# A change to a kernel

A Trainium2 kernel in Tile for eight cores. Each change is traced through the code before it is run; then its result is given, and at the end why.

## The inputs

From the reference program:

~~~python
kernel_name = 'mk_flamingo_gated_d1_seqx_r2_3d3e7c'
~~~

The reference program's inputs, by name, type and shape, before any split over the cores:

~~~text
x: bfloat16 [8, 224, 1024]
ctx_2048: bfloat16 [8, 750, 1024]
g_xattn: bfloat16 [1]
g_ffn: bfloat16 [1]
L0_xattn_Wq: bfloat16 [1024, 1024]
L0_xattn_Wk: bfloat16 [1024, 1024]
L0_xattn_Wv: bfloat16 [1024, 1024]
L0_ffn_w1: bfloat16 [2816, 1024]
L0_ffn_w2: bfloat16 [2816, 1024]
L0_ffn_w3: bfloat16 [1024, 2816]
~~~

## The kernel

This version passes the check below.

~~~python
import math
from concourse import bass, mybir
from concourse.masks import make_identity
F32 = mybir.dt.float32
BF = mybir.dt.bfloat16
ALU = mybir.AluOpType
ACT = mybir.ActivationFunctionType
AX = mybir.AxisListType
ET = mybir.EngineType
GROUPS = [list(range(8))]
CORES = ("core_a", "core_b", "hbm")
def input_shard_spec():
    return {
        "x": (CORES, None, None),
        "ctx_2048": (CORES, None, None),
        "L0_xattn_Wq": (None, CORES),
        "L0_xattn_Wk": (None, CORES),
        "L0_xattn_Wv": (None, CORES),
        "L0_ffn_w1": (None, CORES),
        "L0_ffn_w2": (None, CORES),
        "L0_ffn_w3": (CORES, None),
    }
D = 1024
T = 224
M = 750
H = 32
NT = 22
QT = (0, 96)
NEARLY = 3
def kernel(tc, ins, outs):
    nc = tc.nc
    with tc.manual_schedule(engines={ET.PE, ET.Activation, ET.DVE, ET.SP, ET.Pool}):
        _body(tc, nc, ins, outs[0])
def _body(tc, nc, ins, out):
    x, ctx = ins["x"], ins["ctx_2048"]
    wg = [nc.dram_tensor(f"wg{i}", [8, 128, NT * 128], BF) for i in range(3)]
    def hold(inst, on):
        tc.add_manual_dep(
            inst.ins, on.ins.name,
            mybir.DependencyInfo(mybir.DependencyClass.Sync, mybir.DependencyReason.DATA), reason="order",
        )
    def copy(eng, o, i):
        if eng is nc.scalar:
            return nc.scalar.copy(out=o, in_=i)
        return eng.tensor_copy(out=o, in_=i)
    from contextlib import ExitStack
    es = ExitStack()
    with es:
        keep = es.enter_context(tc.sbuf_pool(name="keep", bufs=1))
        ident = keep.tile([128, 128], BF, name="ident")
        xt = keep.tile([128, 2, D], BF, name="xt")
        x1 = keep.tile([128, 2, D], F32, name="x1")
        xnT = keep.tile([128, 8, T], BF, name="xnT")
        gates = keep.tile([128, 2], F32, name="gates")
        sums = keep.tile([128, 2, H], F32, name="sums")
        st1 = keep.tile([128, 2, 2, 6], F32, name="st1")
        st2 = keep.tile([128, 2, 8, 6], F32, name="st2")
        blk = keep.tile([128, 128], BF, name="blk")
        cst = keep.tile([128, 3], F32, name="cst")
        ones_c = keep.tile([128, 128], F32, name="ones_c")
        th = keep.tile([128, 3, 2], F32, name="th")
        wc_early = [[keep.tile([128, 8, 256], BF, name=f"we{c}_{i}") for i in range(2)] for c in range(NEARLY)]
        ps_ctx = tc.psum_pool(name="ps", bufs=1)
        ps = ps_ctx.__enter__()
        att_ctx = tc.sbuf_pool(name="att", bufs=1)
        att = att_ctx.__enter__()
        ctxT = att.tile([128, 8, 768], BF, name="ctxT")
        wKa = att.tile([128, 8, 512], BF, name="wKa")
        wKb = att.tile([128, 8, 512], BF, name="wKb")
        wQ = att.tile([128, 8, D], BF, name="wQ")
        wV = att.tile([128, 8, D], BF, name="wV")
        kT = att.tile([128, 8, 768], BF, name="kT")
        qT = att.tile([128, 8, T], BF, name="qT")
        vA = att.tile([128, 6, H, 33], BF, name="vA")
        wraw = [att.tile([128, 8, 128], BF, name=f"wraw{i}") for i in range(3)]
        wTa = att.tile([128, 512], BF, name="wTa")
        wTb = att.tile([128, 512], BF, name="wTb")
        wTq = att.tile([128, D], BF, name="wTq")
        wTv = att.tile([128, D], BF, name="wTv")
        fr = [att.tile([128, NT, 128], BF, name=f"fr{i}") for i in range(3)]
        wT = fr
        g2 = att.tile([128, 2], BF, name="g2")
        ld_ctx = tc.sbuf_pool(name="ld", bufs=1)
        ld = ld_ctx.__enter__()
        cn = ld.tile([128, 6, D], BF, name="cn")
        wkv = ins["L0_xattn_Wk"][:, :].rearrange("(t p) d -> p t d", p=128)
        c3 = ctx[0, 0:640, :].rearrange("(t p) d -> p t d", p=128)
        nc.sync.dma_start(out=wraw[0][:, 0:4, :], in_=wkv[:, 0:4, :])
        nc.sync.dma_start(out=cn[:, 0:2, :], in_=c3[:, 0:2, :])
        nc.sync.dma_start(out=cn[:, 2:4, :], in_=c3[:, 2:4, :])
        nc.sync.dma_start(out=cn[:, 4, :], in_=c3[:, 4, :])
        nc.sync.dma_start(out=cn[0:110, 5, :], in_=ctx[0, 640:750, :])
        nc.sync.dma_start(out=wraw[0][:, 4:8, :], in_=wkv[:, 4:8, :])
        make_identity(nc, ident[:])
        nc.scalar.preload_act_table_set("natural_log_exp_and_others")
        nc.vector.memset(blk[:], 0.0)
        for i in range(4):
            nc.vector.memset(blk[32 * i : 32 * i + 32, 32 * i : 32 * i + 32], 1.0 / 32)
        for i, v in enumerate((1e-5, 1e-6, 0.0)):
            nc.vector.memset(cst[:, i : i + 1], v)
        nc.vector.memset(ones_c[:], 1.0)
        nc.vector.memset(ctxT[:, :, M:768], 0.0)
        nc.vector.memset(kT[:, :, M:768], 0.0)
        nc.vector.memset(vA[:, :, :, 32:33], 1.0)
        def transposes(src_list, kp=128):
            p = ps.tile([128, 8, 128], BF, name="tp", tag="pj", bufs=3)
            for j, s in enumerate(src_list):
                nc.tensor.transpose(p[:, j, 0:kp], s, ident[0:kp, 0:kp])
            return p
        def kv_evac(eng, dst, p, n):
            return copy(
                eng, dst.rearrange("p (s c) -> p s c", s=2), p[:, 0:n, :].rearrange("p t (c s) -> p s (t c)", s=2)
            )
        p = transposes([wraw[0][:, j, :] for j in range(4)])
        ev_a = kv_evac(nc.vector, wTa[:], p, 4)
        def tctx(t, eng):
            kp = 128 if t < 5 else 110
            p = transposes([cn[0:kp, t, 128 * j : 128 * j + 128] for j in range(8)], kp)
            copy(eng, ctxT[:, :, 128 * t : 128 * t + kp], p[:, :, 0:kp])
        for t in range(5):
            tctx(t, nc.scalar if t % 2 == 0 else nc.vector)
        p = transposes([wraw[0][:, 4 + j, :] for j in range(4)])
        ev_b = kv_evac(nc.vector, wTb[:], p, 4)
        tctx(5, nc.scalar)
        h = nc.sync.dma_start(out=wraw[1][:], in_=ins["L0_xattn_Wq"][:, :].rearrange("(t p) d -> p t d", p=128))
        hold(h, ev_a)
        nc.sync.dma_start(out=xt[:, 0, :], in_=x[0, 0:128, :])
        nc.sync.dma_start(out=xt[:, 1, :], in_=x[0, 96:224, :])
        nc.sync.dma_start(out=g2[:, 0:1], in_=ins["g_xattn"][None, :].to_broadcast([128, 1]))
        nc.sync.dma_start(out=g2[:, 1:2], in_=ins["g_ffn"][None, :].to_broadcast([128, 1]))
        cc_ctx = tc.collective(replica_groups=GROUPS, shared_outs=[wKa[:], wKb[:], wQ[:], wV[:]], sems=4)
        cc = cc_ctx.__enter__()
        def bcast(i, dst, src):
            inc = cc.remote_dma_broadcast_einops(dst[:], src[:], remote_sem=cc.sems[i], repeat="R p f -> S p R f")
            cc.wait_inc(cc.sems[i], inc, acquire=[dst[:]])
        bcast(0, wKa, wTa)
        bcast(1, wKb, wTb)
        wk = None
        state = dict(n=0, t=10.5)
        queue = []
        def later(lag, fn):
            queue.append((state["n"] + lag, len(queue), fn))
        def flush():
            due = sorted([q for q in queue if q[0] <= state["n"]], key=lambda q: q[:2])
            for q in due:
                queue.remove(q)
            for q in due:
                q[2]()
        mk = {}
        def kv_of(g):
            if g < 4:
                return (wKa if g < 2 else wKb), 128 * (g % 2), 256
            return wV, 128 * (g - 4), 512
        def norm_tail(raw, sq, dst, n, key):
            def f1():
                p2 = ps.tile([128, 512], F32, name="p2", tag="pj", bufs=3)
                nc.tensor.matmul(p2[:, 0:n], lhsT=blk[:], rhs=sq, start=True, stop=True)
                r = wk.tile([128, 375], F32, name="rr", tag="rr", bufs=2)
                nc.scalar.activation(out=r[:, 0:n], in_=p2[:, 0:n], func=ACT.Ln, bias=cst[:, 1:2])
                nc.scalar.activation(out=r[:, 0:n], in_=r[:, 0:n], func=ACT.Exp, scale=-0.5)
                def f2():
                    nc.vector.tensor_tensor(out=dst, in0=raw, in1=r[:, 0:n], op=ALU.mult)
                    mk[key] = state["t"] + 0.6
                later(1, f2)
            later(1, f1)
        def K(g, hf):
            w, o, _ = kv_of(g)
            c0 = 375 * hf
            p = ps.tile([128, 512], F32, name="pp", tag="pj", bufs=3)
            for dt in range(8):
                nc.tensor.matmul(
                    p[:, 0:375], lhsT=w[:, dt, o : o + 128], rhs=ctxT[:, dt, c0 : c0 + 375], start=dt == 0, stop=dt == 7
                )
            raw = wk.tile([128, 375], BF, name="raw", tag="raw", bufs=4)
            nc.vector.tensor_copy(out=raw[:], in_=p[:, 0:375])
            sq = wk.tile([128, 375], BF, name="sq", tag="sq", bufs=4)
            nc.vector.tensor_tensor(out=sq[:], in0=raw[:], in1=raw[:], op=ALU.mult)
            norm_tail(raw[:], sq[:], kT[:, g, c0 : c0 + 375], 375, ("k", g, hf))
        def Q(g):
            p = ps.tile([128, 512], F32, name="pq", tag="pj", bufs=3)
            for dt in range(8):
                nc.tensor.matmul(
                    p[:, 0:T], lhsT=wQ[:, dt, 128 * g : 128 * g + 128], rhs=xnT[:, dt, :], start=dt == 0, stop=dt == 7
                )
            raw = wk.tile([128, 375], BF, name="qraw", tag="raw", bufs=4)
            nc.vector.tensor_copy(out=raw[:, 0:T], in_=p[:, 0:T])
            sq = wk.tile([128, 375], BF, name="qsq", tag="sq", bufs=4)
            nc.vector.tensor_tensor(out=sq[:, 0:T], in0=raw[:, 0:T], in1=raw[:, 0:T], op=ALU.mult)
            norm_tail(raw[:, 0:T], sq[:, 0:T], qT[:, g, :], T, ("q", g))
        def V(j, k2):
            w, _, s = kv_of(2 * j)
            o = s + 256 * (j - 2 if j >= 2 else 0)
            for kt in (2 * k2, 2 * k2 + 1):
                p = ps.tile([128, 512], F32, name="pv", tag="pj", bufs=3)
                for dt in range(8):
                    nc.tensor.matmul(
                        p[:, 0:256], lhsT=ctxT[:, dt, 128 * kt : 128 * kt + 128], rhs=w[:, dt, o : o + 256],
                        start=dt == 0, stop=dt == 7,
                    )
                nc.vector.tensor_copy(
                    out=vA[:, kt, 8 * j : 8 * j + 8, 0:32], in_=p[:, 0:256].rearrange("p (h c) -> p h c", c=32)
                )
            mk[("v", j, k2)] = state["t"] + 2.5
        Ps = {}
        def S(g, kp):
            if kp == 0:
                Ps[g] = wk.tile([128, 4, 6, T], BF, name="P", tag="P", bufs=3)
            s = ps.tile([128, 4, 512], F32, name="s", tag="s", bufs=1)
            for j in range(2):
                kt = 2 * kp + j
                for i in range(4):
                    nc.tensor.matmul(
                        s[:, i, T * j : T * j + T],
                        lhsT=kT[32 * i : 32 * i + 32, g, 128 * kt : 128 * kt + 128],
                        rhs=qT[32 * i : 32 * i + 32, g, :],
                        start=True, stop=True, tile_position=(32 * i, 0),
                    )
            nc.scalar.activation(
                out=Ps[g][:, :, 2 * kp : 2 * kp + 2, :].rearrange("p i t q -> p i (t q)"),
                in_=s[:, :, 0 : 2 * T], func=ACT.Exp, scale=32.0**-0.5,
            )
        def AV(g):
            P = Ps[g]
            o = ps.tile([128, 2, 4, 64], F32, name="o", tag="av", bufs=1)
            for q in range(2):
                for i in range(4):
                    for kt in range(6):
                        kp = 128 if kt < 5 else 110
                        nc.tensor.matmul(
                            o[:, q, i, 0:33],
                            lhsT=P[0:kp, i, kt, QT[q] : QT[q] + 128],
                            rhs=vA[0:kp, kt, 4 * g + i, :],
                            start=kt == 0, stop=kt == 5,
                        )
            def epi():
                sm = sums[:, :, 4 * g : 4 * g + 4]
                nc.vector.tensor_copy(out=sm, in_=o[:, :, :, 32])
                rg = wk.tile([128, 2, 4], F32, name="rg", tag="rg", bufs=2)
                nc.vector.reciprocal(out=rg[:], in_=sm)
                nc.vector.tensor_scalar(out=rg[:], in0=rg[:], scalar1=gates[:, 0:1], scalar2=None, op0=ALU.mult)
                tmp = wk.tile([128, 2, 4, 32], F32, name="tmp", tag="tmp", bufs=2)
                nc.vector.tensor_tensor(
                    out=tmp[:], in0=o[:, :, :, 0:32], in1=rg[:].unsqueeze(3).to_broadcast([128, 2, 4, 32]), op=ALU.mult
                )
                nc.vector.tensor_tensor(
                    out=x1[:, :, 128 * g : 128 * g + 128],
                    in0=tmp[:].rearrange("p q i c -> p q (i c)"),
                    in1=xt[:, :, 128 * g : 128 * g + 128], op=ALU.add,
                )
                for q in range(2):
                    nc.vector.bn_stats(out=st2[:, q, g, :], in_=x1[:, q, 128 * g : 128 * g + 128])
            if g == 7:
                epi()
            else:
                later(1, epi)
        def ln_stats(src, stats, pool):
            mv = pool.tile([128, 2, 2], F32, name="mv", tag="mv", bufs=1)
            rs = pool.tile([128, 2], F32, name="rs", tag="rs", bufs=1)
            xn = pool.tile([128, 2, D], BF, name="xn", tag="xn", bufs=1)
            for q in range(2):
                nc.vector.bn_aggr(out=mv[:, q, :], in_=stats[:, q, :, :].rearrange("p a b -> p (a b)"))
            nc.scalar.activation(out=rs[:], in_=mv[:, :, 1], func=ACT.Ln, bias=cst[:, 0:1])
            nc.scalar.activation(out=rs[:], in_=rs[:], func=ACT.Exp, scale=-0.5)
            for q in range(2):
                nc.vector.tensor_scalar(
                    out=xn[:, q, :], in0=src[:, q, :], scalar1=mv[:, q, 0:1], scalar2=rs[:, q : q + 1],
                    op0=ALU.subtract, op1=ALU.mult,
                )
            return xn
        def ln_T(xn, q):
            o0, c0 = ((0, 0), (32, 128))[q]
            p = transposes([xn[:, q, 128 * j : 128 * j + 128] for j in range(8)])
            copy((nc.vector, nc.scalar)[q], xnT[:, :, c0 : c0 + 128 - o0], p[:, :, o0:128])
        def tq():
            p = transposes([wraw[1][:, j, :] for j in range(8)])
            copy(nc.scalar, wTq[:], p[:].rearrange("p t o -> p (t o)"))
            bcast(2, wQ, wTq)
            for i, nm in enumerate(["L0_ffn_w1", "L0_ffn_w2"]):
                h = nc.sync.dma_start(out=fr[i][:], in_=ins[nm][:, :].rearrange("(t p) d -> p t d", p=128))
                if i == 0:
                    hold(h, cc.triggers[2])
            nc.sync.dma_start(out=fr[2][:], in_=ins["L0_ffn_w3"][:, :].rearrange("p (t h) -> p t h", h=128))
            nc.sync.dma_start(out=wraw[2][:], in_=ins["L0_xattn_Wv"][:, :].rearrange("(t p) d -> p t d", p=128))
        def gate():
            ge = att.tile([128, 2], F32, name="ge")
            nc.scalar.activation(out=ge[:], in_=g2[:], func=ACT.Exp, scale=2.0)
            nc.vector.tensor_scalar(out=ge[:], in0=ge[:], scalar1=1.0, scalar2=None, op0=ALU.add)
            nc.vector.reciprocal(out=ge[:], in_=ge[:])
            nc.vector.tensor_scalar(out=gates[:], in0=ge[:], scalar1=-2.0, scalar2=1.0, op0=ALU.mult, op1=ALU.add)
        lnx = {}
        def ln1():
            for q in range(2):
                for c in range(2):
                    nc.vector.bn_stats(out=st1[:, q, c, :], in_=xt[:, q, 512 * c : 512 * c + 512])
            lnx["xn"] = ln_stats(xt, st1, wk)
            gate()
        def tx():
            ln_T(lnx["xn"], 0)
            ln_T(lnx["xn"], 1)
        def tv():
            p = transposes([wraw[2][:, j, :] for j in range(8)])
            kv_evac(nc.vector, wTv[:], p, 8)
            bcast(3, wV, wTv)
            cc_ctx.__exit__(None, None, None)
        def fT(i, t0):
            n = min(8, NT - t0)
            p = transposes([fr[i][:, t0 + k, :] for k in range(n)])
            copy(nc.vector, wT[i][:, t0 : t0 + n, :], p[:, 0:n, :])
        def gsum():
            part = att.tile([128, 8], F32, name="part")
            nc.vector.memset(part[:, 6:8], 0.0)
            for i in range(3):
                for c in range(2):
                    junk = wk.tile([128, 11, 128], BF, name="junk", tag="qa", bufs=1)
                    nc.scalar.activation(
                        out=junk[:], in_=fr[i][:, 11 * c : 11 * c + 11, :], func=ACT.Abs,
                        accum_out=part[:, 2 * i + c : 2 * i + c + 1],
                    )
            def g1():
                pg = ps.tile([128, 512], F32, name="pg", tag="pj", bufs=3)
                nc.tensor.matmul(pg[0:1, 0:8], lhsT=ones_c[:, 0:1], rhs=part[:], start=True, stop=True)
                gp = keep.tile([1, 8], F32, name="gp")
                nc.vector.tensor_copy(out=gp[:], in_=pg[0:1, 0:8])
                gall = keep.tile([1, 8, 8], F32, name="gall")
                with tc.collective(replica_groups=GROUPS, shared_outs=[gall[:]], sems=1, stream="g") as c2:
                    inc = c2.remote_dma_broadcast_einops(
                        gall[:], gp[:], remote_sem=c2.sems[0], repeat="R p f -> S p R f"
                    )
                    c2.wait_inc(c2.sems[0], inc, acquire=[gall[:]])
                def g2_():
                    gs = keep.tile([1, 4], F32, name="gs")
                    nc.vector.tensor_reduce(out=gs[:], in_=gall[:].rearrange("p r (f c) -> p f r c", c=2), axis=AX.XY, op=ALU.add)
                    pg2 = ps.tile([128, 512], F32, name="pg2", tag="pj", bufs=3)
                    nc.tensor.matmul(pg2[:, 0:4], lhsT=ones_c[0:1, :], rhs=gs[:], start=True, stop=True)
                    gsb = keep.tile([128, 3], F32, name="gsb")
                    nc.vector.tensor_scalar(
                        out=gsb[:], in0=pg2[:, 0:3], scalar1=1.0 / (2816 * 1024), scalar2=1e-8, op0=ALU.mult, op1=ALU.add
                    )
                    for s, v in ((0, 0.5), (1, -0.5)):
                        nc.vector.tensor_scalar(out=th[:, :, s], in0=gsb[:], scalar1=v, scalar2=None, op0=ALU.mult)
                later(3, g2_)
            later(2, g1)
        fcc = {}
        def quant(i, c):
            v = wT[i][:, 11 * c : 11 * c + 11, :]
            a = wk.tile([128, 11, 128], BF, name="qa", tag="qa", bufs=1)
            nc.vector.tensor_scalar(out=a[:], in0=v, scalar1=th[:, i, 1:2], scalar2=None, op0=ALU.is_lt)
            nc.vector.tensor_scalar(out=v, in0=v, scalar1=th[:, i, 0:1], scalar2=None, op0=ALU.is_gt)
            nc.vector.tensor_tensor(out=v, in0=v, in1=a[:], op=ALU.subtract)
            if c == 1:
                if not fcc:
                    fcc["ctx"] = tc.collective(replica_groups=GROUPS, shared_outs=[w[:] for w in wg], sems=3, stream="g")
                    fcc["cc"] = fcc["ctx"].__enter__()
                c3_ = fcc["cc"]
                inc = c3_.remote_dma_broadcast_einops(
                    wg[i][:, :, :], wT[i][:].rearrange("p t f -> p (t f)"), remote_sem=c3_.sems[i], repeat="R p f -> S R p f"
                )
                c3_.wait_inc(c3_.sems[i], inc, acquire=[wg[i][:, :, :]])
                if i == 2:
                    fcc["ctx"].__exit__(None, None, None)
                if i == 1:
                    for cq in range(NEARLY):
                        load_w12(wc_early[cq], cq)
        def load_w12(tiles, c):
            for i in range(2):
                nc.sync.dma_start(
                    out=tiles[i][:], in_=wg[i][:, :, 256 * c : 256 * c + 256].rearrange("r p f -> p r f")
                )
        ld_ctx.__exit__(None, None, None)
        wk_ctx = tc.sbuf_pool(name="wk", bufs=1, reuse_waits="tile")
        wk = wk_ctx.__enter__()
        Kc, Qc, Vc = 1.54, 0.92, 2.1
        heavy = [("K", 0, 0), ("K", 0, 1), ("V", 0, 0), ("V", 0, 1), ("V", 0, 2), ("K", 1, 0), ("K", 1, 1),
                 ("Q", 0), ("Q", 1)]
        heavy += [("V", 1, 0), ("V", 1, 1), ("V", 1, 2)]
        for g in (2, 3, 4, 5):
            heavy += [("K", g, 0), ("K", g, 1), ("Q", g)]
        heavy += [("V", 2, 0), ("V", 2, 1), ("V", 2, 2)]
        for g in (6, 7):
            heavy += [("K", g, 0), ("K", g, 1), ("Q", g)]
        heavy += [("V", 3, 0), ("V", 3, 1), ("V", 3, 2)]
        timed = [(12.5, tq, 0.55), (15.5, ln1, 0), (17.5, tx, 1.1)]
        timed += [(30.0, gsum, 0)]
        timed += [(31.0, tv, 0.55)]
        for i in range(3):
            for t0 in (0, 8, 16):
                timed.append((31.5 + 1.5 * (3 * i + t0 / 8), lambda i=i, t0=t0: fT(i, t0), 0.5))
        for i in range(3):
            for c in range(2):
                timed.append((46.0 + 2.5 * (2 * i + c), lambda i=i, c=c: quant(i, c), 0))
        timed.sort(key=lambda z: z[0])
        sq = [(g, kp) for g in range(8) for kp in range(3)]
        avq = list(range(8))
        exp_done = {}
        last_s = [-10.0]
        def run_light():
            t = state["t"]
            while timed and timed[0][0] <= t:
                _, fn, c = timed.pop(0)
                fn()
                state["t"] += c
            t = state["t"]
            if avq:
                g = avq[0]
                if (g, 2) in exp_done and exp_done[(g, 2)] <= t and mk.get(("v", g // 2, 2), 1e9) <= t:
                    AV(g)
                    avq.pop(0)
                    state["t"] += 1.35
            t = state["t"]
            if sq and t >= last_s[0] + 1.95:
                g, kp = sq[0]
                ok = all(mk.get(k, 1e9) <= t for k in (("k", g, 0), ("k", g, 1), ("q", g)))
                ok = ok and (kp > 0 or g < 3 or g - 3 not in avq)
                if ok:
                    S(g, kp)
                    sq.pop(0)
                    last_s[0] = t
                    state["t"] += 0.45
                    exp_done[(g, kp)] = t + 2.6
        for u in heavy:
            if u[0] == "K":
                K(u[1], u[2])
                c = Kc
            elif u[0] == "Q":
                Q(u[1])
                c = Qc
            else:
                V(u[1], u[2])
                c = Vc
            state["t"] += c
            state["n"] += 1
            flush()
            run_light()
        guard = 0
        while queue or sq or avq or timed:
            state["n"] += 1
            state["t"] += 0.5
            flush()
            run_light()
            guard += 1
            assert guard < 500
        xn2 = ln_stats(x1, st2, wk)
        ln_T(xn2, 0)
        ln_T(xn2, 1)
        wk_ctx.__exit__(None, None, None)
        att_ctx.__exit__(None, None, None)
        ps_ctx.__exit__(None, None, None)
        fp = es.enter_context(tc.sbuf_pool(name="ffn", bufs=1, reuse_waits="tile"))
        ps2 = es.enter_context(tc.psum_pool(name="ps2", bufs=1, reuse_waits="tile"))
        hT = fp.tile([128, NT, T], BF, name="hT")
        w3 = fp.tile([128, 8, NT, 128], BF, name="w3")
        wts = dict(enumerate(wc_early))
        for c in range(NEARLY, 11):
            wts[c] = [fp.tile([128, 8, 256], BF, name=f"wc{i}", tag=f"wc{i}", bufs=4) for i in range(2)]
            load_w12(wts[c], c)
            for c2 in ([0, 1, 2, 3] if c == NEARLY else [c]):
                nc.sync.dma_start(
                    out=w3[:, :, 2 * c2 : 2 * c2 + 2, :].rearrange("p r t d -> p r (t d)"),
                    in_=wg[2][:, :, 256 * c2 : 256 * c2 + 256].rearrange("r p f -> p r f"),
                )
        def up(t):
            w = wts[t // 2]
            o = 128 * (t % 2)
            u = ps2.tile([128, 2, T], F32, name="u", tag="u", bufs=4)
            for i in range(2):
                for dt in range(8):
                    nc.tensor.matmul(
                        u[:, i, :], lhsT=w[i][:, dt, o : o + 128], rhs=xnT[:, dt, :], start=dt == 0, stop=dt == 7
                    )
            sg = fp.tile([128, T], F32, name="sg", tag="sg", bufs=3)
            nc.scalar.activation(out=sg[:], in_=u[:, 0, :], func=ACT.Sigmoid)
            nc.vector.tensor_tensor(out=hT[:, t, :], in0=sg[:], in1=u[:, 1, :], op=ALU.mult)
        for t in range(NT):
            up(t)
        gat = [fp.tile([128, 8, 512], BF, name=f"gat{i}") for i in range(4)]
        with tc.collective(replica_groups=GROUPS, shared_outs=[g[:] for g in gat], sems=4) as cc:
            for dc in range(2):
                for q in range(2):
                    i = 2 * dc + q
                    y = ps2.tile([128, 512], F32, name="y", tag="y", bufs=4)
                    for t in range(NT):
                        nc.tensor.matmul(
                            y[:], lhsT=hT[:, t, QT[q] : QT[q] + 128], rhs=w3[:, 4 * dc : 4 * dc + 4, t, :],
                            start=t == 0, stop=t == NT - 1,
                        )
                    obc = fp.tile([128, 512], BF, name="obc", tag=f"obc{i}")
                    nc.vector.scalar_tensor_tensor(
                        out=obc[:], in0=y[:], scalar=gates[:, 1:2],
                        in1=x1[:, q, 512 * dc : 512 * dc + 512], op0=ALU.mult, op1=ALU.add,
                    )
                    inc = cc.remote_dma_broadcast_einops(
                        gat[i][:], obc[:], remote_sem=cc.sems[i], repeat="R p f -> S p R f",
                    )
                    cc.wait_inc(cc.sems[i], inc, acquire=[gat[i][:]])
                    r0, o0 = ((0, 0), (32, 128))[q]
                    nc.sync.dma_start(
                        out=out[:, o0 : o0 + 128 - r0, 512 * dc : 512 * dc + 512].rearrange("b t d -> t b d"),
                        in_=gat[i][r0:128, :, :],
                    )
~~~

## The check

Each version is built for the chip and then run in the instruction-level simulator with its race detector on. The run must end, and the outputs must be finite and agree with the reference within bounds. A version can fail by a data race, a semaphore race, a deadlock, NaN or inf, wrong values, a read of memory that it has not written, or a refusal by the build. The simulator fills memory that was never written with NaN and refuses most reads of bytes that still belong to an earlier tile. Tile gives a tile its slot at its first write; tiles of one tag take their slots in the order in which the code first writes them, while other ready work may be reordered; a deadlock over slots is found when the kernel is built.

## Change 1, to the kernel above

~~~diff
--- before.py
+++ after.py
@@ -27,6 +27,7 @@
 NT = 22
 QT = (0, 96)
 NEARLY = 3
+TG = (38.0, 42.0, 46.0)
 def kernel(tc, ins, outs):
     nc = tc.nc
     with tc.manual_schedule(engines={ET.PE, ET.Activation, ET.DVE, ET.SP, ET.Pool}):
@@ -306,16 +307,15 @@
             n = min(8, NT - t0)
             p = transposes([fr[i][:, t0 + k, :] for k in range(n)])
             copy(nc.vector, wT[i][:, t0 : t0 + n, :], p[:, 0:n, :])
-        def gsum():
-            part = att.tile([128, 8], F32, name="part")
-            nc.vector.memset(part[:, 6:8], 0.0)
-            for i in range(3):
-                for c in range(2):
-                    junk = wk.tile([128, 11, 128], BF, name="junk", tag="qa", bufs=1)
-                    nc.scalar.activation(
-                        out=junk[:], in_=fr[i][:, 11 * c : 11 * c + 11, :], func=ACT.Abs,
-                        accum_out=part[:, 2 * i + c : 2 * i + c + 1],
-                    )
+        part = att.tile([128, 8], F32, name="part")
+        nc.vector.memset(part[:, 6:8], 0.0)
+        def gsum(i, c):
+            junk = wk.tile([128, 11, 128], BF, name="junk", tag="qa", bufs=1)
+            nc.scalar.activation(
+                out=junk[:], in_=fr[i][:, 11 * c : 11 * c + 11, :], func=ACT.Abs,
+                accum_out=part[:, 2 * i + c : 2 * i + c + 1],
+            )
+        def gx():
             def g1():
                 pg = ps.tile([128, 512], F32, name="pg", tag="pj", bufs=3)
                 nc.tensor.matmul(pg[0:1, 0:8], lhsT=ones_c[:, 0:1], rhs=part[:], start=True, stop=True)
@@ -380,14 +380,17 @@
             heavy += [("K", g, 0), ("K", g, 1), ("Q", g)]
         heavy += [("V", 3, 0), ("V", 3, 1), ("V", 3, 2)]
         timed = [(12.5, tq, 0.55), (15.5, ln1, 0), (17.5, tx, 1.1)]
-        timed += [(30.0, gsum, 0)]
-        timed += [(31.0, tv, 0.55)]
+        for i in range(3):
+            for c in range(2):
+                timed.append((TG[i] + 2.0 * c, lambda i=i, c=c: gsum(i, c), 0))
+        timed += [(TG[2] + 3.0, gx, 0)]
+        timed += [(TG[2] + 3.5, tv, 0.55)]
         for i in range(3):
             for t0 in (0, 8, 16):
-                timed.append((31.5 + 1.5 * (3 * i + t0 / 8), lambda i=i, t0=t0: fT(i, t0), 0.5))
+                timed.append((TG[i] + 1.5 * (t0 / 8) + 2.5, lambda i=i, t0=t0: fT(i, t0), 0.5))
         for i in range(3):
             for c in range(2):
-                timed.append((46.0 + 2.5 * (2 * i + c), lambda i=i, c=c: quant(i, c), 0))
+                timed.append((TG[2] + 12.0 + 2.5 * (2 * i + c), lambda i=i, c=c: quant(i, c), 0))
         timed.sort(key=lambda z: z[0])
         sq = [(g, kp) for g in range(8) for kp in range(3)]
         avq = list(range(8))
@@ -418,6 +421,7 @@
                     state["t"] += 0.45
                     exp_done[(g, kp)] = t + 2.6
         for u in heavy:
+            state["n"] += 1
             if u[0] == "K":
                 K(u[1], u[2])
                 c = Kc
@@ -428,7 +432,6 @@
                 V(u[1], u[2])
                 c = Vc
             state["t"] += c
-            state["n"] += 1
             flush()
             run_light()
         guard = 0
~~~

### Trace

1. The diff, hunk by hunk.
 - `TG = (38.0, 42.0, 46.0)`: new schedule constants.
 - `gsum`: `part` and its memset move to setup; `gsum(i, c)` now does one Abs pass over half of `fr[i]` (tag `qa`, one slot). `gx` holds the rest: `g1`, and inside it `g2_`.
 - `timed`: six gsum entries, gx at 49.0, tv at 49.5, fT at TG[i]+2.5, +4.0 and +5.5, quant from 58.0 in steps of 2.5. This touches `fr`/`wT`, `wTv`, `wV`, `th` and `wg`.
 - Heavy loop: `state["n"] += 1` moves ahead of the unit, which changes when `later` closures come due.

2. `part`: it is allocated from `att`, and DVE zeroes columns 6:8. ACT's `accum_out=part[:, 2 * i + c ...]` writes columns 0 to 5. With all six gsum calls issued before gx, the matmul in `g1` reads eight written columns. Their times are 38, 40, 42, 44, 46 and 48, all below 49. This closes.

3. Can fT overwrite `fr` before gsum reads it, given `wT = fr`? For each i, gsum(i,1) is at TG[i]+2.0 and fT(i,0) at TG[i]+2.5, and the sorted list issues them in that order. Tile orders the write after the read. This closes.

4. Moving `n`: formerly `later(1, f1)` in K was due at the flush just after that same K. Now f1 is due after the next unit and f2 after the one following. `raw` is thus live across three units and `sq` across two, against `bufs=4`, so the slots suffice. `mk[key]` is still set only in f2, so S never issues ahead of the write to kT or qT. AV's `later(1, epi)` is registered in run_light, after the increment both before and now, so the `av` slot behaves as it did.

5. Does `th` have its writer before its first reader? The only writer is in `g2_`: `nc.vector.tensor_scalar(out=th[:, :, s], ...)`. It is reached by `later(2, g1)` from gx, then `later(3, g2_)` from g1, so five units after gx. The reader is quant: `scalar1=th[:, i, 1:2]`. quant fires on `t` alone and checks nothing about g2_. The times must therefore be run by hand.

6. First trips, giving t after each heavy unit and then after run_light.
 - U1 K 12.04. U2 K 13.58, tq, 14.13. U3 V 16.23, ln1. U4 V 18.33, tx, 19.43. U5 V 21.53. U6 K 23.07. U7 K 24.61.
 - U8 Q 25.53. U9 Q 26.45. U10 V 28.55; f2 of Q0 sets mk to 29.15, so there is no S yet.
 - U11 V 30.65, S(0,0), 31.10. U12 V 33.20, S(0,1), 33.65. U13 K 35.19, S(0,2), 35.64, with exp_done 37.79. U14 K 37.18, S(1,0), 37.63.

7. Middle trips.
 - U15 Q2 38.55: gsum(0,0); AV(0) gives 39.90; S(1,1) gives 40.35.
 - U16 K 41.89: gsum(0,1); fT(0,0) gives 42.39; S(1,2) gives 42.84.
 - U17 K 44.38: gsum(1,0), fT(0,8), fT(0,16), gsum(1,1) give 45.38; AV(1) gives 46.73; S(2,0) gives 47.18.
 - U18 Q3 48.10: fT(1,0), fT(1,8), gsum(2,0), fT(1,16), gsum(2,1) give 49.60; S(2,1) gives 50.05.
 - U19 K 51.59: fT(2,0), gx, tv, fT(2,8), fT(2,16) give 53.64; S(2,2) gives 54.09. gx ran with n=19, so g1 is due at n=21.

8. The deciding trips.
 - U20 K 55.63: f2 of Q3 sets mk to 56.23. exp_done(2,2) is 56.24, so neither AV nor S runs.
 - U21 Q4 56.55: the flush runs g1, which registers g2_ for n=24. AV(2) gives 57.90 and S(3,0) gives 58.35.
 - U22 K(5,0) 59.89: the flush finds g2_ not due (24 > 22). run_light then meets quant(0,0) at 58.0 ≤ 59.89 and issues it.
 The reader precedes the writer by two units. The margin is not a rounding matter: t had already passed 58 at the end of U21, while the flush that writes `th` follows U24.

9. Could something else supply `th` or hold quant back? `th = keep.tile([128, 3, 2], F32, name="th")` has no memset; the setup memsets cover blk, cst, ones_c, ctxT, kT, vA and part. Tile derives an order from accesses already traced, so a read issued before any write has no producer to wait for. The later write in g2_ would merely be placed after that read. DVE therefore takes `scalar1` from bytes never written. quant(0,1), at 60.5, is also ahead of g2_ if it falls due at U23: that unit adds 1.54 for K(5,1), passing 61.4, so it runs there and triggers the broadcast of `wg[0]` from the bad ternary values.

10. In the old timing gsum stood at 30.0 and quant at 46.0, a gap of 16. The new gap is 9.0 from gx, and gx itself ran late, at 51.59 on the clock.

11. Remaining places. tv issues at U19, and V(2,0), the first reader of `wV`, comes after Q(5) at U25, so that order holds. tv closes the first collective at U19, before g1 opens the `g` stream at U21. The `qa` slot passes from junk to quant's `a` in code order. Each new operand form already stood in the old gsum, on the same engine.

12. Weighing: one fault was found, and it is certain because the Python clock fixes the issue order. quant(0,0) should read `th` before its sole writer is issued. The forecast is a refused or NaN read of never-written memory. Had the NaN merely gone through is_lt and is_gt, zeros and wrong values would follow, but the read comes first.

Verdict before the run: it reads memory that it has not written, or goes out of bounds (chance of passing: 4 in 100).

### Result

The version read memory that it had not written, or went out of bounds.

~~~text
concourse.bass_interp.WorkerFailure: Worker process crashed during simulation: 1 (exit code 1), 2 (exit code 1), 3 (exit code 1), 4 (exit code 1), 5 (exit code 1), 6 (exit code 1), 7 (exit code 1), 8 (exit code 1)
Worker 1 raised RuntimeError: Attempt to read data for sbuf tensor wV_127 (id: 28) accessed memory that's uninitialized
(The other workers' errors are in this exception's `raised`, and on stderr.)
~~~

## Trying a fix

The message names `wV`, not `th`. Step 11 overlooks that `kv_of(g)` returns `wV` for every g of 4 or more, so its first reader is K(4,0), the nineteenth unit. By the trace's clock U18 enters `run_light` at 48.10, below tv's 49.5; U19 then issues K(4,0) before its own `run_light` issues tv, whose `bcast(3, wV, wTv)` is the only writer. The line `(TG[2] + 3.5, tv, 0.55)` set this off. tv needs only `wraw[2]`, so its old time 31.0 supplies the writer at U12. The same slip stands at `th`, as steps 5 to 8 found: quant precedes `g2_`. Its start must lie beyond U22's clock; moving quant keeps the split sums and the lags `later(2, g1)` and `later(3, g2_)`.

~~~diff
--- before.py
+++ after.py
@@ -385,5 +385,5 @@
                 timed.append((TG[i] + 2.0 * c, lambda i=i, c=c: gsum(i, c), 0))
         timed += [(TG[2] + 3.0, gx, 0)]
-        timed += [(TG[2] + 3.5, tv, 0.55)]
+        timed += [(31.0, tv, 0.55)]
         for i in range(3):
             for t0 in (0, 8, 16):
@@ -391,5 +391,5 @@
         for i in range(3):
             for c in range(2):
-                timed.append((TG[2] + 12.0 + 2.5 * (2 * i + c), lambda i=i, c=c: quant(i, c), 0))
+                timed.append((TG[2] + 18.0 + 2.5 * (2 * i + c), lambda i=i, c=c: quant(i, c), 0))
         timed.sort(key=lambda z: z[0])
         sq = [(g, kp) for g in range(8) for kp in range(3)]
~~~

With tv at U12, every K and V unit that reads `wV` follows its broadcast. The recomputed clock puts gx in U18, g1 in the flush of U20 and `g2_` in that of U23; U22 enters `run_light` at 59.89, so quant at 64.0 follows the write of `th`. All three `fT` sets precede it. No tile grows. The remaining risk is a slot or ordering fault from the moved `state["n"]`, hidden until now; three live `raw` tiles against four slots make it small. Chance of passing: 88 in 100.

The patched version passed the check.

The pass confirms that both orders now stand, but proves neither hunk alone: no run had shown the `th` fault, and the patched version was not run on a chip. The patch cures by issuing each writer first. It gives up the later `tv` and moves quant 6.0 further back. Quant still rests on fixed times; queueing it from `g2_` would tie it to the write itself.

## Why change 1 failed

`wait_inc` with `acquire=` makes this core's later reads and writes of the buffer wait, not its earlier ones, which is settled from the tools' source, so a matmul issued earlier does not wait. Before the change, `tv` at 31.0 and quant at 46.0, after `gsum` at 30.0, kept writers first. A read of `th` issued first has no producer either. On a chip, too, nothing would hold K(4,0) back until the broadcast had landed (not run).

The trace in hindsight. It reached the outcome by a wrong cause. The trace blamed `th`; the run stopped on `wV`.

Step 11 is false: "V(2,0), the first reader of `wV`". K(4,0), unit 19, comes six units before it, and "so that order holds" falls with it.

Step 12 weighs one fault only; the one that the message reports is missing from it.

The clock values of steps 6 to 8 recount correctly. One order in step 7 is wrong, without effect on the clock: at U18 gsum(2,0) and fT(1,8) both stand at 46.0, and the stable sort puts gsum(2,0), appended first, ahead.

The `th` fault is real in the code, though no run reported it. The patched version lacks it: quant starts at 64.0, after the flush of U23 in which `g2_` writes `th`.

To carry over. When a change delays the first writer of a buffer, such as a broadcast, in a clock-driven issue list, look up every unit that reads the buffer, also through a selector function (here `kv_of`), and check that the earliest one is issued after that writer.
